# A change to a kernel

A Trainium2 kernel in raw Bass. Each change is traced through the code before it is run; then its result is given, and at the end why.

## The inputs

From the reference program:

~~~python
kernel_name = 'mk_flamingo_gated_d1_seqx_r8_4a3878'
~~~

The reference program's inputs, by name, type and shape:

~~~text
x: float32 [16, 128, 128]
ctx_1024: float32 [16, 128, 128]
g_xattn: float32 [1]
g_ffn: float32 [1]
L0_xattn_Wq: float32 [128, 128]
L0_xattn_bq: float32 [128]
L0_xattn_Wk: float32 [128, 128]
L0_xattn_bk: float32 [128]
L0_xattn_Wv: float32 [128, 128]
L0_xattn_bv: float32 [128]
L0_xattn_Wo: float32 [128, 128]
L0_xattn_bo: float32 [128]
L0_ffn_gate_w: float32 [128, 8]
L0_ffn_gate_b: float32 [8]
L0_ffn_w1: float32 [8, 128, 512]
L0_ffn_b1: float32 [8, 512]
L0_ffn_w2: float32 [8, 512, 128]
L0_ffn_b2: float32 [8, 128]
~~~

## The kernel

This version passes the check below. Parts that the changes do not touch are left out, as marked.

~~~python
import numpy as np
import concourse.bass as bass
from concourse import mybir
from contextlib import ExitStack
SEQS, QLEN, D = 16, 128, 128
HEADS, HD = 16, 8
EXPERTS, HID = 8, 512
TOKENS = SEQS * QLEN
P = 128
CHUNK = 4
CT = CHUNK * QLEN
CHUNKS = SEQS // CHUNK
PAIRS = HEADS // 2
TERMS = 6
SLOTS = 8
HALVES = 2
ROWS = 64
RING = 2
NPART = 3
VW = HD + 1
VZ = 2 * VW
HC = HID // P
CAP = TOKENS + P
TILES = TOKENS // P + EXPERTS - 1
XW = D + EXPERTS
RW = 144
SCALE_AT, SHIFT_AT, TOKEN_AT = XW, XW + 1, XW + 2
# ... lines 28 to 33 stand in the diff
LATE = TILES - EARLY
FIRST_PACK = (("wk", D), ("bk", 1), ("wq", D), ("bq", 1), ("ident", P), ("bv", 1))
VALUE_PACK = (("wv", D),)
LATE_PACK = (("wo", D), ("wog", EXPERTS), ("gate_w", EXPERTS), ("centre", P), ("wo_rows", D), ("bo_col", 1),
             ("expert_no", EXPERTS), ("region", EXPERTS), ("upto", EXPERTS * EXPERTS), ("tiles_no", TILES),
             ("token_no", SEQS), ("row_no", 1), ("spare", RW))
HALF_PACK = (("identb", P), ("before", P))
ROW_PACK = (("bo", D), ("bog", EXPERTS), ("gate_b", EXPERTS), ("gates", 2))
TERM_PARTS = {"q": (0, 1, 2, 0, 1, 0), "k": (0, 0, 0, 1, 1, 2)}
def build(nc, io):
    fp32, bf16 = mybir.dt.float32, mybir.dt.bfloat16
    i32, u32 = mybir.dt.int32, mybir.dt.uint32
    ALU, ACT, AX = mybir.AluOpType, mybir.ActivationFunctionType, mybir.AxisListType
    ds = bass.ds
    rows_dram = nc.dram_tensor("rows_dram", [EXPERTS * CAP + P, RW], fp32, kind="Internal").ap()
    with ExitStack() as ctx:
        def sb(name, shape, dt=fp32):
            return ctx.enter_context(nc.sbuf_tensor(name, shape, dt))
        def sem(name):
            return ctx.enter_context(nc.semaphore(name))
        packs = {n: sb(f"{n}_pack", [P, sum(w for _, w in fields)], dt)
                 for n, fields, dt in (("first", FIRST_PACK, fp32), ("value", VALUE_PACK, fp32), ("late", LATE_PACK, fp32),
                                       ("half", HALF_PACK, bf16), ("row", ROW_PACK, fp32))}
        def field(pack, fields, name, width=None):
            at = 0
# ... lines 59 to 68 left out
        identb, before = (field("half", HALF_PACK, n) for n, _ in HALF_PACK)
# ... lines 70 to 95 left out
        probs = [sb(f"probs{u}", [P, HALVES, 2, CHUNK, P]) for u in range(2)]
        oT = [sb(f"oT{u}", [P, HALVES, P]) for u in range(2)]
# ... lines 98 to 101 left out
        logit, top, shifted, escore, hit = (sb(n, E3) for n in ("logit", "top", "shifted", "escore", "hit"))
        found = sb("found", E3, u32)
        best2 = sb("best2", [P, SEQS, 2])
        chosenb = [sb(f"chosenb{g}", [P, GROUP + 1, EXPERTS], bf16) for g in range(GROUPS)]
        apart, lead, pickno, esum, erec, w_a, w_b, weight, place = (
            sb(n, [P, SEQS]) for n in ("apart", "lead", "pickno", "esum", "erec", "w_a", "w_b", "weight", "place"))
# ... lines 108 to 114 left out
        bases, limit, limit_step = sb("bases", [P, GROUPS, EXPERTS]), sb("limit", [P, EXPERTS + 1]), sb("limit_step", [P, EXPERTS])
# ... lines 116 to 134 left out
        pairs = [ctx.enter_context(nc.psum_tensor(f"pair{i}", [P, 2 * CT], fp32)) for i in range(3)]
        act_bank, dve_bank = (ctx.enter_context(nc.psum_tensor(f"bank{i}", [P, CT], fp32)) for i in (6, 7))
        bank = [pair[:, k * CT:(k + 1) * CT] for pair in pairs for k in range(2)]
        bank += [act_bank[:, :], dve_bank[:, :]]
        pv_out = act_bank[:, 0:HALVES * P].rearrange("p (t q) -> p t q", t=HALVES)
        heads_turned = act_bank[:, 256:384]
        max_turned = act_bank[0:4 * PAIRS, 384:384 + P // 2].bitcast(bf16)
        pv_turned = dve_bank[:, 0:HALVES * P]
        projected = dve_bank[:, 256:256 + XW]
        gate_x = dve_bank[:, 392:392 + CHUNK * EXPERTS]
        ranks = dve_bank[:, 424:424 + (GROUP + 1) * EXPERTS].rearrange("p (t e) -> p t e", e=EXPERTS)
# ... lines 146 to 166 left out
        s_s2, s_exp, s_pv, s_ot, s_ott = (sem(n) for n in (
            "shifted_halves_ready", "probs_halves_ready", "pv_done", "pv_evacuated", "pv_transposed"))
        s_rs, s_norm, s_ht, s_htc, s_wo, s_x1 = (sem(n) for n in (
            "sums_inverted", "heads_normalised", "heads_transposed", "headsT_ready", "output_projected", "x1_ready"))
        s_st2, s_ag2, s_veps2, s_rstd2 = (sem(n) for n in ("x1_stats_ready", "x1_moments_ready", "x1_veps_ready", "x1_rstd_ready"))
        s_shift, s_gexp, s_oh, s_rank, s_routed = (sem(n) for n in (
            "gate_logits_shifted", "gate_exp_ready", "choice_ready", "ranks_ready", "row_places_ready"))
        s_scat, s_scat_last = sem("first_rows_scattered"), sem("last_rows_scattered")
        s_base = sem("next_group_bases_ready")
# ... lines 176 to 184 left out
        class Order:
            def __init__(self, eng, s):
                self.eng, self.sem, self.n, self.at = eng, s, 0, {}
            def after(self, ins):
                self.mark(ins, None)
                self.eng.wait_ge(self.sem, self.n)
            def mark(self, ins, what):
                self.n += 1
                ins.then_inc(self.sem, 1)
                self.at[what] = self.n
# ... lines 195 to 208 left out
        FRONT_K, FRONT_Q, FRONT_G = {2: 2, 6: 3}, {3: 2, 7: 3}, {4: 2, 8: 3}
        ROUTE, PLACE = {9: 0, 13: 1}, {11: 0}
        def items(n):
            return [n - lag if 0 <= n - lag < SEQS else None for lag in (0, LAG_MT, LAG_S2, LAG_PV, LAG_HT)]
        def pair_uses():
            for n in range(SEQS):
                q, _, s, _, _ = items(n)
                for t in range(HALVES):
                    if s is not None:
                        yield "shifted", s, t
                    if q is not None:
                        yield "score", q, t
                if n in FRONT_K:
                    yield "k", FRONT_K[n], 0
                if n in FRONT_Q:
                    yield "q", FRONT_Q[n], 0
        uses = list(pair_uses())
        home = {use: k % 3 for k, use in enumerate(uses)}
        ahead = {use: uses[k - 3] if k >= 3 else ("start", k, 0) for k, use in enumerate(uses)}
        for k, s in enumerate(range(SEQS - LAG_S2, SEQS)):
            for t, last in enumerate((("score", SEQS - 1, 0), ("shifted", SEQS - LAG_S2 - 1, 1))):
                home["shifted", s, t] = home[last]
                ahead["shifted", s, t] = ("shifted", s - 1, t) if k else last
        spare_pair = home["score", SEQS - 1, 1]
        assert sorted({home["shifted", SEQS - 1, 0], home["shifted", SEQS - 1, 1], spare_pair}) == [0, 1, 2]
        late_turned, late_projected = bank[2 * spare_pair], bank[2 * spare_pair + 1][:, 0:XW]
        late_sums = bank[2 * home["shifted", SEQS - 1, 0]][:, 0:HALVES * P].rearrange("p (t q) -> p t q", t=HALVES)
        late_heads, late_max = late_turned[:, 0:P], late_turned[0:4 * PAIRS, P:P + P // 2].bitcast(bf16)
        def front_bank(n, c):
            if c < 2:
                return bank[{"k": (0, 3), "q": (2, 5)}[n][c]]
            return bank[2 * home[n, c, 0]]
        def turned_bank(c):
            return bank[(1, 4)[c]] if c < 2 else bank[2 * home["k", c, 0] + 1]
        def value_bank(c):
            return bank[6] if c < 2 else bank[2 * home["q", c, 0] + 1]
        def group(g):
            return slice(g * GROUP, (g + 1) * GROUP)
        def out_place(t):
            if t < EARLY - 1:
                return bank[6][:, t * D:(t + 1) * D]
            return bank[5 + (t - EARLY + 1) % 2][:, 0:D]
        block = ctx.enter_context(nc.Block())
        @block.sync
        def _(sp):
            def load_x(c):
                sp.dma_start(x[:, chunk(c), 0:D], io["x"][:, chunk(c), :]).then_inc(s_xin[c], 16)
            def load_ctx(c):
                sp.dma_start(ctxT[:, c * CT:(c + 1) * CT], io["ctxT"][:, c * CT:(c + 1) * CT]).then_inc(s_cin[c], 16)
            def slots(c):
                zeros = io["zeros"].to_broadcast([2 * HD, PAIRS * CT])
                for n, slot, source in (("k", 6, io["minus"]), ("k", 7, zeros), ("q", 6, zeros), ("q", 7, zeros)):
                    sp.dma_start(stack[n][slot:P:SLOTS, c].rearrange("r g t -> r (g t)"), source).then_inc(s_slots[c], 16)
            def fill(n, c, k):
# ... lines 263 to 311 left out
            sp.wait_ge(s_scat, 16 * (SEQS - GROUP))
# ... lines 313 to 316 left out
            sp.wait_ge(s_scat_last, 16 * GROUP)
# ... lines 318 to 321 left out
        def _(pool):
# ... lines 323 to 358 left out
            def powers2(g):
                pool.wait_ge(s_veps2, g + 1)
                G.tensor_tensor(rstd2[:, group(g)], veps2[:, group(g)], power[:, group(g)], ALU.pow).then_inc(s_rstd2, 1)
            def scatter(seqs):
                for t in seqs:
                    pool.wait_ge(s_routed, t // GROUP + 1)
                    pool.indirect_dma_start(rows_dram, bass.IndirectOffsetOnAxis(ap=rowpos[:, t:t + 1], axis=0),
                                            routed[:, t, :], None).then_inc(s_scat if t < SEQS - GROUP else s_scat_last, 16)
            def split_max(n):
                pool.wait_ge(s_mx, HALVES * (n + 1))
# ... lines 369 to 434 left out
        def _(act):
# ... lines 436 to 485 left out
            def exponent(s, t):
                if t == 0:
                    wait(act, s_pv, s - 1)
                act.wait_ge(s_s2, HALVES * s + t + 1)
                A(probs[s % 2][:, t].rearrange("p h g q -> p (h g q)"), pairs[home["shifted", s, t]][:, :], ACT.Exp,
                  scale=HD ** -0.5).then_inc(s_exp, 1)
            def gate_exp(g):
                act.wait_ge(s_shift, g + 1)
                A(escore[:, group(g), :], shifted[:, group(g), :], ACT.Exp).then_inc(s_gexp, 1)
# ... lines 495 to 505 left out
            for n in range(SEQS):
# ... lines 507 to 522 left out
                    c, u = seq_of(m)
                    act.wait_ge(s_mtc, m + 1)
                    act.dma_start(qst[6:P:32, c, :, u], nmaxT[m % 2][:, :]).then_inc(s_mrow[m % 4], 16)
                if n - 1 in ROUTE:
                    gate_exp(ROUTE[n - 1])
                if s is not None:
                    exponent(s, 1)
                if n in FRONT_K:
                    high("k", FRONT_K[n])
                    turn_out(FRONT_K[n])
                if n in FRONT_Q:
                    high("q", FRONT_Q[n])
                    values(FRONT_Q[n])
            exponent(13, 0)
            act.wait_ge(s_ht, 12)
            act.wait_ge(s_mt, 16)
            copy_max(15, late_max)
            copy_heads(11, late_heads)
            exponent(13, 1)
            act.wait_ge(s_pv, 13)
            copy_sums(12)
            exponent(14, 0)
            act.wait_ge(s_pv, 14)
            copy_sums(13)
            act.wait_ge(s_ht, 13)
# ... lines 548 to 559 stand in the diff
            copy_heads(14, late_heads)
            act.wait_ge(s_ht, 16)
            copy_heads(15, late_heads)
            def copy_w1(t):
                e = act.value_load(tab[0:1, t:t + 1], min_val=0, max_val=EXPERTS - 1)
                A(w1cur[t % R], wexp[:, ds(e, 1), HC * D:WROW].rearrange("p a w -> p (a w)"), ACT.Copy).then_inc(s_w1, 1)
            def scale_rows(t):
                act.wait_ge(s_tile[t % LOADS], 16 * (t // LOADS + 1))
                wait(act, s_tt, t - R + 1)
                A(scaled[t % R], rows[t][:, 0:D], ACT.Identity, bias=rows[t][:, SHIFT_AT:SHIFT_AT + 1],
                  scale=rows[t][:, SCALE_AT:SCALE_AT + 1]).then_inc(s_z, 1)
            def turn_rows(t):
                act.wait_ge(s_tt, t + 1)
                wait(act, s_up, t - R + 1)
                A(rowsT[t % R], bank[0][:, 0:P], ACT.Copy).then_inc(s_ttc, 1)
            def relu(t):
                act.wait_ge(s_up, t + 1)
                wait(act, s_down, t - R + 1)
                for c in range(HC if t < EARLY else HC - 1):
                    ins = A(hidT[t % R][:, c, :], bank[1 + t % 2][:, c * P:(c + 1) * P], ACT.Relu,
                            bias=w1cur[t % R][:, HID + c:HID + c + 1])
                ins.then_inc(s_ra, 1)
            act.wait_ge(s_taba, 1)
# ... lines 583 to 590 stand in the diff
                    scale_rows(t + 1)
                if t < TILES:
                    turn_rows(t)
                if t > 0:
                    relu(t - 1)
                if t + 1 == EARLY:
                    scale_rows(t + 1)
        @block.vector
        def _(dve):
            order = Order(dve, s_chain)
            V = nc.vector
            V.memset(onesb[:, :], 1.0).then_inc(s_ones, 1)
            V.memset(qst[:, 0].rearrange("p g t -> p (g t)").bitcast(fp32), 0.0).then_inc(s_clear["q"], 1)
            for g in range(GROUPS):
                V.memset(chosenb[g][:, GROUP, :], 0.0)
            V.memset(done[:, EXPERTS:EXPERTS + 1], 0.0)
            V.memset(again[:, 0:EARLY], 0)
            V.memset(limit[:, EXPERTS:EXPERTS + 1], float(EXPERTS * CAP + P))
            V.memset(routed[:, :, SCALE_AT:RW], 0.0)
            def first_stats(c):
                dve.wait_ge(s_xin[c], 16)
                for b in range(c * CHUNK, (c + 1) * CHUNK):
                    ins = V.bn_stats(stats[:, b, :], x[:, b, 0:D])
                order.after(ins)
# ... lines 615 to 638 left out
            V.tensor_copy(gwc[:, :], bank[7][:, 0:EXPERTS]).then_inc(s_gwc, 1)
# ... lines 640 to 647 left out
            def first_gates():
                dve.wait_ge(s_gox, 1)
                V.tensor_copy(wog, bank[7][:, 8:16])
                dve.wait_ge(s_row, 16)
                V.tensor_copy(bog, bank[7][:, 16:24]).then_inc(s_wog, 1)
                dve.wait_ge(s_shift1, 2)
                x_gate(0, bank[7][:, 64:96])
                x_gate(1, bank[7][:, 96:128])
                dve.wait_ge(s_gates, 1)
            turned = pv_turned.rearrange("p (j w) -> p j w", w=32)[:, :, 0:VZ].rearrange("p j (r d) -> p j r d", r=2)
            def maxima(q, t):
                if t == 0:
                    wait(dve, s_nm, q - 1)
                dve.wait_ge(s_s1, HALVES * q + t + 1)
                V.reduce_max(smax[q % 2][:, :, CHUNK * t:CHUNK * (t + 1)],
                             pairs[home["score", q, t]][:, :].rearrange("p (h g k) -> p h g k", h=2, g=CHUNK), axis=AX.X)\
# ... lines 664 to 670 left out
            def second_veps(g):
                dve.wait_ge(s_ag2, GROUP * (g + 1))
                V.tensor_scalar(veps2[:, group(g)], mv2[:, group(g), 1], EPS, None, ALU.add).then_inc(s_veps2, 1)
            GE = [P, GROUP, EXPERTS]
# ... lines 675 to 678 left out
            def scale_logits(g):
                dve.wait_ge(s_rstd2, g + 1)
                of = group(g)
                order.mark(V.tensor_tensor(logit[:, of, :], routed[:, of, D:XW], wide(rstd2[:, of]), ALU.mult), "logit")
            def bias_logits(g):
                of = group(g)
                order.need("logit")
                order.mark(V.tensor_tensor(logit[:, of, :], logit[:, of, :], all_rows(gate_b), ALU.add), "logit")
            def sort_logits(g):
                order.need("logit")
                for t in range(g * GROUP, (g + 1) * GROUP):
                    ins = V.max(top[:, t, :], logit[:, t, :])
                order.mark(ins, "top")
            def shift_logits(g):
                of = group(g)
                order.need("top")
                V.tensor_tensor(shifted[:, of, :], top[:, of, :], top[:, of, 0:1].to_broadcast(GE), ALU.subtract)\
                 .then_inc(s_shift, 1)
            def find_experts(g):
                order.need("top")
                for t in range(g * GROUP, (g + 1) * GROUP):
                    ins = V.max_index(found[:, t, :], top[:, t, :], logit[:, t, :])
                order.mark(ins, "found")
            def take_best(g):
                of = group(g)
                order.need("found")
                order.mark(V.tensor_copy(best2[:, of, :], found[:, of, 0:2]), "best")
            def how_far_apart(g):
                of = group(g)
                order.need("best")
# ... lines 709 to 717 stand in the diff
                order.need("lead")
                order.mark(V.scalar_tensor_tensor(out=pickno[:, of], in0=lead[:, of], scalar=0.0, in1=best2[:, of, 0],
                                                  op0=ALU.max, op1=ALU.add), "pick")
            def mark_choice(g):
                order.need("pick")
                V.tensor_tensor(chosenb[g][:, 0:GROUP, :], all_rows(expert_no), wide(pickno[:, group(g)]), ALU.is_equal)\
# ... lines 724 to 729 stand in the diff
                order.mark(V.scalar_tensor_tensor(out=w_b[:, of], in0=lead[:, of], scalar=0.0, in1=escore[:, of, 0],
                                                  op0=ALU.is_le, op1=ALU.mult), "sums")
            def invert_sums(g):
                of = group(g)
                order.need("sums")
                V.reciprocal(erec[:, of], esum[:, of])
                order.mark(V.tensor_tensor(weight[:, of], w_a[:, of], w_b[:, of], ALU.add), "weight")
            def weigh_rows(g):
                of = group(g)
                order.need("weight")
                order.mark(V.tensor_tensor(weight[:, of], weight[:, of], erec[:, of], ALU.mult), "weight")
            def scale_rows(g):
                of = group(g)
                order.need("weight")
                order.mark(V.tensor_tensor(routed[:, of, SCALE_AT], weight[:, of], rstd2[:, of], ALU.mult), "scale")
            def shift_rows(g):
                of = group(g)
                order.need("scale")
                V.scalar_tensor_tensor(out=routed[:, of, SHIFT_AT], in0=mv2[:, of, 0], scalar=-1.0, in1=routed[:, of, SCALE_AT],
                                       op0=ALU.mult, op1=ALU.mult)
            def choose(g):
                scale_logits(g)
                bias_logits(g)
                sort_logits(g)
                shift_logits(g)
                find_experts(g)
                take_best(g)
                how_far_apart(g)
            def weigh(g):
                take_lead(g)
                pick_later(g)
                mark_choice(g)
                sum_scores(g)
                invert_sums(g)
                weigh_rows(g)
                scale_rows(g)
                shift_rows(g)
            def base(g):
                return region if g == 0 else bases[:, g, :] if g < GROUPS else limit[:, 0:EXPERTS]
            def add_bases(g):
                of = group(g)
                order.mark(V.tensor_tensor(hit[:, of, :], ranks[:, 0:GROUP, :], all_rows(base(g)), ALU.add), "hit")
                V.tensor_tensor(base(g + 1), ranks[:, GROUP, :], base(g), ALU.add).then_inc(s_base, 1)
            def keep_chosen(g):
                of = group(g)
                order.need("hit")
                order.mark(V.tensor_tensor(hit[:, of, :], hit[:, of, :], chosenb[g][:, 0:GROUP, :], ALU.mult), "hit")
            def sum_places(g):
                of = group(g)
                order.need("hit")
                order.mark(V.reduce_sum(place[:, of], hit[:, of, :], axis=AX.X), "place")
            def round_places(g):
                of = group(g)
                order.need("place")
                V.tensor_copy(rowpos[:, of], place[:, of]).then_inc(s_routed, 1)
            def to_places(g):
                add_bases(g)
                keep_chosen(g)
                sum_places(g)
                round_places(g)
            E88 = [P, EXPERTS, EXPERTS]
            def past_ends(tiles, of_each):
                shape = [P, tiles, EXPERTS]
                order.after(V.tensor_tensor(tab8[:, :, :], upto, of_each.unsqueeze(1).to_broadcast(E88), ALU.mult))
                order.after(V.reduce_sum(ends[:, :], tab8[:, :, :], axis=AX.X))
                order.after(V.tensor_tensor(past[:, 0:tiles, :], ends[:, :].unsqueeze(1).to_broadcast(shape),
                                            tiles_no[:, 0:tiles].unsqueeze(2).to_broadcast(shape), ALU.is_le))
                order.after(V.reduce_sum(tile_e[:, 0:tiles], past[:, 0:tiles, :], axis=AX.X))
                if tiles == LATE:
                    V.tensor_tensor(past_limit[:, :, :], past[:, :, :], limit_step[:, :].unsqueeze(1).to_broadcast(shape), ALU.mult)
                order.after(V.tensor_tensor(past[:, 0:tiles, :], past[:, 0:tiles, :],
                                            adjust[:, :].unsqueeze(1).to_broadcast(shape), ALU.mult))
                order.after(V.reduce_sum(tile_r[:, 0:tiles], past[:, 0:tiles, :], axis=AX.X))
            def early_counts():
                dve.wait_ge(s_base, GROUPS - 1)
                order.after(V.tensor_tensor(count_i[:, :], base(GROUPS - 1), region, ALU.subtract))
                order.after(V.tensor_scalar(count_i[:, :], count_i[:, :], 7, None, ALU.arith_shift_right))
                order.after(V.tensor_copy(full[:, :], count_i[:, :]))
                order.after(V.tensor_scalar(adjust[:, :], full[:, :], -float(P), float(CAP), ALU.mult, ALU.add))
            def early_table():
                past_ends(EARLY, full[:, :])
                V.tensor_scalar(tab[:, 0:EARLY], tile_e[0:1, 0:EARLY], float(EXPERTS - 1), None, ALU.min)
                order.after(V.tensor_scalar(tile_at[:, 0:EARLY], tiles_no[:, 0:EARLY], float(P), float(P), ALU.mult, ALU.add))
                V.tensor_tensor(tab[:, TILES:TILES + EARLY], tile_at[0:1, 0:EARLY], tile_r[0:1, 0:EARLY], ALU.add).then_inc(s_taba, 1)
            def early_done():
                order.after(V.tensor_tensor(behind[:, :], full[:, :], ends[:, :], ALU.subtract))
                order.after(V.tensor_scalar(behind[:, :], behind[:, :], float(EARLY), 0.0, ALU.add, ALU.max))
                order.after(V.tensor_tensor(done[:, 0:EXPERTS], behind[:, :], full[:, :], ALU.min))
                order.after(V.tensor_tensor(behind[:, :], done[:, 1:EXPERTS + 1], done[:, 0:EXPERTS], ALU.subtract))
                V.tensor_scalar(first_at[:, :], done[:, 0:1], float(P), float(P), ALU.mult, ALU.add)
            def late_table():
                dve.wait_ge(s_base, GROUPS)
# ... lines 822 to 838 left out
            def weighted_heads(v):
# ... lines 840 to 842 left out
                V.tensor_tensor(heads_out[:, :, :, :], turned[:, :, :, 0:HD],
                                rsum[:, :, :].unsqueeze(3).to_broadcast([P, PAIRS, 2, HD]), ALU.mult).then_inc(s_norm, 1)
# ... lines 845 to 848 left out
            for n in range(SEQS):
# ... lines 850 to 862 left out
                if g3 is not None:
                    keep_chosen(g3)
                    scale_rows(g3)
# ... lines 866 to 869 left out
                if g3 is not None:
                    sum_places(g3)
                    shift_rows(g3)
# ... lines 873 to 879 left out
                if g2 is not None:
                    sum_scores(g2)
                if g3 is not None:
                    round_places(g3)
# ... lines 884 to 889 left out
                if g2 is not None:
                    invert_sums(g2)
# ... lines 892 to 903 left out
                if n in PLACE:
                    dve.wait_ge(s_rank, PLACE[n] + 1)
# ... lines 906 to 915 left out
                if g2 is not None:
                    add_bases(g2)
                    weigh_rows(g2)
# ... lines 919 to 922 left out
            weigh_rows(1)
            moments(10)
            gather_moments(10)
            dve.wait_ge(s_rank, 2)
            add_bases(1)
            scale_rows(1)
            dve.wait_ge(s_wo, 12)
            add_x(11, late_projected)
            keep_chosen(1)
            shift_rows(1)
            moments(11)
            sum_places(1)
            gather_moments(11)
            round_places(1)
            second_veps(2)
            dve.wait_ge(s_ott, 13)
            weighted_heads(12)
            dve.wait_ge(s_ott, 14)
            weighted_heads(13)
            scale_logits(2)
            dve.wait_ge(s_wo, 13)
            add_x(12, late_projected)
            bias_logits(2)
            moments(12)
            sort_logits(2)
            gather_moments(12)
            shift_logits(2)
            find_experts(2)
            take_best(2)
            how_far_apart(2)
# ... lines 953 to 989 stand in the diff
            late_table()
            def expert_of(t):
                return dve.value_load(tab[0:1, t:t + 1], min_val=0, max_val=EXPERTS - 1)
            def copy_w1(t, e):
                wait(dve, s_up, t - R + 1)
                wait(dve, s_ra, t - R + 1)
                V.tensor_copy(w1cur[t % R], wexp[:, ds(e, 1), HC * D:WROW].rearrange("p a w -> p (a w)")).then_inc(s_w1, 1)
            def add_b2(t, e):
                dve.wait_ge(s_tile[t % LOADS], 16 * (t // LOADS + 1))
                V.tensor_tensor(result[t], rows[t][:, 0:D], b2g[:, ds(e, 1), :].rearrange("p a d -> p (a d)"), ALU.add)\
                 .then_inc(s_xb2, 1)
            def relu(t):
                dve.wait_ge(s_up, t + 1)
                dve.wait_ge(s_w1, t + 1)
                c = HC - 1
                V.tensor_scalar(hidT[t % R][:, c, :], bank[3 + t % 2][:, 0:P], w1cur[t % R][:, HID + c:HID + c + 1], 0.0,
                                ALU.add, ALU.max).then_inc(s_rv, 1)
            def add_out(t):
                dve.wait_ge(s_down, max(t + 1, EARLY - 1))
                dve.wait_ge(s_xb2, t + 1)
                V.scalar_tensor_tensor(out=result[t], in0=out_place(t), scalar=gates[:, 1:2], in1=result[t],
                                       op0=ALU.mult, op1=ALU.add).then_inc(s_res, 1)
            dve.wait_ge(s_tabb, 1)
            dve.wait_ge(s_b2g, 1)
            dve.wait_ge(s_w1, EARLY)
            AHEAD = 2
            for t in range(EARLY, EARLY + AHEAD):
# ... lines 1017 to 1031 left out
        def _(pe):
# ... lines 1033 to 1052 left out
            def keep_warm(times, where=bank[5]):
                for k in range(times):
                    M(where, onesb[:, :], onesb[:, 0:1].to_broadcast([P, CT]), start=True, stop=True)
            pe.wait_ge(s_ones, 1)
            keep_warm(WARM)
            pe.wait_ge(s_first, 16)
            project_k(0)
            keep_warm(6)
# ... lines 1061 to 1063 left out
            keep_warm(3)
            project_q(0)
            pe.wait_ge(s_late, 16)
            M(bank[7][:, 0:EXPERTS], centre, gate_w, start=True, stop=True).then_inc(s_gwp, 1)
# ... lines 1068 to 1071 left out
            M(bank[7][:, 8:16], wo_rows, gwc[:, :], start=True, stop=True)
            M(bank[7][:, 16:24], bo_col.to_broadcast([P, P]), gwc[:, :], start=True, stop=True)
            gate_of_x(0, bank[7][:, 64:96])
            pe.wait_ge(s_xn["pool"], 1)
            turn_x(1)
            keep_warm(3)
# ... lines 1078 to 1080 left out
            def pair_free(use):
                kind, k, t = ahead[use]
                if kind == "score":
                    pe.wait_ge(s_mx, HALVES * k + t + 1)
                elif kind == "shifted":
                    pe.wait_ge(s_exp, HALVES * k + t + 1)
# ... lines 1087 to 1098 left out
                else:
                    pe.wait_ge(s_rest["q"], 2)
                    pe.wait_ge(s_xtc, 2)
            def scores(q, t):
                c, u = seq_of(q)
                if q % CHUNK == 0 and t == 0:
                    for n in "kq":
                        pe.wait_ge(s_stack[n][c], ALL_STACK)
                    pe.wait_ge(s_slots[c], 64 if c else 16)
                pair_free(("score", q, t))
                out = pairs[home["score", q, t]]
                for g in range(CHUNK * t, CHUNK * (t + 1)):
                    for hp in range(2):
                        at = CT * hp + P * (g % CHUNK)
                        ins = M(out[:, at:at + P], qst[rows64(hp), c, g, u], kst[rows64(hp), c, g, u], start=True, stop=True)
                ins.then_inc(s_s1, 1)
            def shifted_scores(s, t):
                c, u = seq_of(s)
                if t == 0:
                    pe.wait_ge(s_mrow[s % 4], 16 * (s // 4 + 1))
                pair_free(("shifted", s, t))
                out = pairs[home["shifted", s, t]]
                for g in range(CHUNK * t, CHUNK * (t + 1)):
                    for hp in range(2):
                        at = CT * hp + P * (g % CHUNK)
                        ins = M(out[:, at:at + P], kst[rows64(hp), c, g, u], qst[rows64(hp), c, g, u], start=True, stop=True)
                ins.then_inc(s_s2, 1)
            def rank(g):
                pe.wait_ge(s_oh, g + 1)
                M(ranks, before, chosenb[g][:, :, :], start=True, stop=False)
                for b in range(GROUP):
                    ins = M(ranks[:, b + 1:, :], onesb[:, :], chosenb[g][:, b:b + 1, :].to_broadcast([P, GROUP - b, EXPERTS]),
                            start=False, stop=b == GROUP - 1)
                ins.then_inc(s_rank, 1)
            def weigh_values(v, pv_out=pv_out):
                pe.wait_ge(s_exp, HALVES * (v + 1))
                pe.wait_ge(s_vc, v // CHUNK + 1)
                for half in range(HALVES):
                    for r in range(2):
                        for j in range(CHUNK):
                            ins = M(pv_out[32 * j:32 * j + VZ, half, :], vall[:, v, CHUNK * half + j, VZ * r:VZ * (r + 1)],
                                    probs[v % 2][:, half, r, j, :], start=r == 0, stop=r == 1)
                ins.then_inc(s_pv, 1)
            def turn_max(m, out=max_turned):
                pe.wait_ge(s_nm, m + 1)
                T(out, nmax[m % 2][:, :, :, :].rearrange("p h s g -> p (h s g)"), identb).then_inc(s_mt, 1)
            def turn_heads(h, out=heads_turned):
                pe.wait_ge(s_norm, h + 1)
                T(out, heads_out[:, :, :, :].rearrange("p j r d -> p (j r d)"), ident).then_inc(s_ht, 1)
            def turn_sums(v):
                pe.wait_ge(s_ot, v + 1)
                for half in range(HALVES):
                    ins = T(pv_turned[:, half * P:(half + 1) * P], oT[v % 2][:, half, :], ident)
                ins.then_inc(s_ott, 1)
            def project_out(h, out=projected):
                pe.wait_ge(s_htc, h + 1)
                M(out, headsT[:, :], wox, start=True, stop=True).then_inc(s_wo, 1)
            for n in range(SEQS):
# ... lines 1157 to 1175 left out
                if n == 0:
                    pe.wait_ge(s_vc, 1)
                    project_v(1)
                    gate_of_x(1, bank[7][:, 96:128]).then_inc(s_gox, 1)
# ... lines 1180 to 1191 left out
                if v is not None or h is not None or n in FRONT_G or n in PLACE:
                    pe.wait_ge(s_vc, 2)
                    wait(pe, s_norm, n - LAG_PV)
                    wait(pe, s_x1, n - LAG_HT)
                    wait(pe, s_xg, len([k for k in FRONT_G if k < n]) + 2)
                    wait(pe, s_base, len([k for k in PLACE if k < n]))
# ... lines 1198 to 1203 left out
                if n in PLACE:
                    rank(PLACE[n])
            shifted_scores(13, 0)
            shifted_scores(13, 1)
            pe.wait_ge(s_mx, HALVES * SEQS)
            turn_max(15, late_max)
            turn_heads(11, late_heads)
            pe.wait_ge(s_ot, 12)
            pe.wait_ge(s_mtc, 15)
            pe.wait_ge(s_htc, 11)
            weigh_values(12)
            pe.wait_ge(s_norm, 12)
            pe.wait_ge(s_x1, 11)
            rank(1)
            project_out(11, late_projected)
            shifted_scores(14, 0)
            shifted_scores(14, 1)
            pe.wait_ge(s_base, 2)
            turn_sums(12)
            weigh_values(13)
            pe.wait_ge(s_mtc, 16)
            turn_heads(12, late_heads)
            turn_sums(13)
            pe.wait_ge(s_x1, 12)
            project_out(12, late_projected)
            shifted_scores(15, 0)
            turn_heads(13, late_heads)
# ... lines 1231 to 1240 stand in the diff
            turn_heads(14, late_heads)
            pe.wait_ge(s_base, 3)
            pe.wait_ge(s_norm, 15)
            turn_sums(15)
            pe.wait_ge(s_x1, 14)
            project_out(14, late_projected)
            pe.wait_ge(s_htc, 15)
            turn_heads(15, late_heads)
# ... lines 1249 to 1260 stand in the diff
                wait(pe, s_ttc, t)
                T(bank[0][:, 0:P], scaled[t % R], ident).then_inc(s_tt, 1)
            def up(t):
                pe.wait_ge(s_ttc, t + 1)
                pe.wait_ge(s_w1, t + 1)
                wait(pe, s_ra, t - 1)
                wait(pe, s_rv, t - 1 - EARLY)
                for c in range(HC):
                    out = bank[1 + t % 2][:, c * P:(c + 1) * P] if t < EARLY or c < HC - 1 else bank[3 + t % 2][:, 0:P]
                    ins = M(out, w1cur[t % R][:, c * P:(c + 1) * P], rowsT[t % R], start=True, stop=True)
                ins.then_inc(s_up, 1)
            def down(t):
                if t == EARLY:
                    pe.wait_ge(s_tabb, 1)
                e = pe.value_load(tab[0:1, t:t + 1], min_val=0, max_val=EXPERTS - 1)
                if t >= EARLY:
                    pe.wait_ge(s_res, t - 1)
                    pe.wait_ge(s_rv, t - EARLY + 1)
                pe.wait_ge(s_ra, t + 1)
                for c in range(HC):
                    ins = M(out_place(t), hidT[t % R][:, c, :], wexp[:, ds(e, 1), c * D:(c + 1) * D].rearrange("p a d -> p (a d)"),
                            start=c == 0, stop=c == HC - 1)
                ins.then_inc(s_down, 1)
            for t in range(TILES + 2):
                if t < TILES:
# ... lines 1286 to 1291 stand in the diff
           L0_xattn_Wo, L0_xattn_bo, L0_ffn_gate_w, L0_ffn_gate_b, L0_ffn_w1, L0_ffn_b1, L0_ffn_w2, L0_ffn_b2):
    import concourse.bacc as bacc
    from concourse.bass_utils import run_bass_kernel_spmd
    import ml_dtypes
    a = {k: np.asarray(v) for k, v in dict(
        x=x, ctx=ctx_1024, wq=L0_xattn_Wq, bq=L0_xattn_bq, wk=L0_xattn_Wk, bk=L0_xattn_bk, wv=L0_xattn_Wv,
        bv=L0_xattn_bv, wo=L0_xattn_Wo, bo=L0_xattn_bo, gw=L0_ffn_gate_w, gb=L0_ffn_gate_b, w1=L0_ffn_w1,
        b1=L0_ffn_b1, w2=L0_ffn_w2, b2=L0_ffn_b2, gx=g_xattn, gf=g_ffn).items()}
    def by_parity(w):
        return w.reshape(PAIRS, 2, HD, -1).transpose(1, 2, 0, 3).reshape(D, -1)
    f, e = np.float32, np.arange(EXPERTS)
    spare = np.zeros((P, RW), f)
    spare[:, TOKEN_AT] = np.full(P, TOKENS, np.int32).view(f)
    minus = np.zeros((2 * HD, PAIRS * CT), ml_dtypes.bfloat16)
    minus[0:2 * HD:4] = -1
    values = {
        "wq": by_parity(a["wq"]).T, "wk": by_parity(a["wk"]).T, "wv": a["wv"].T, "wo": a["wo"].T,
        "wog": np.zeros((D, EXPERTS), f), "wo_rows": a["wo"], "bo_col": a["bo"][:, None], "bog": np.zeros((1, EXPERTS), f),
        "centre": (np.eye(D) - np.full((D, D), 1 / D)).astype(f),
        "bq": by_parity(a["bq"]), "bk": by_parity(a["bk"]), "bv": a["bv"][:, None], "bo": a["bo"][None],
        "gates": np.concatenate([a["gx"], a["gf"]])[None], "gate_w": a["gw"], "gate_b": a["gb"][None],
        "ident": np.eye(P, dtype=f), "identb": np.eye(P, dtype=ml_dtypes.bfloat16),
        "before": np.triu(np.ones((P, P)), 1).astype(ml_dtypes.bfloat16),
        "expert_no": np.tile(e.astype(f), (P, 1)), "region": np.tile((e * CAP + P).astype(f), (P, 1)),
# ... lines 1316 to 1338 left out
~~~

## The check

Each version is built for the chip and then run in the instruction-level simulator with its race detector on. The run must end, and the outputs must be finite and agree with the reference within bounds. A version can fail by a data race, a semaphore race, a deadlock, NaN or inf, wrong values, a read of memory that it has not written, or a refusal by the build. The simulator fills memory that was never written with NaN and refuses most reads of bytes that still belong to an earlier tile. The race detector takes semaphore waits and drains, with what follows from them, as order. Queue order serves between TensorE's matmuls and transposes, except in the row-tile case below; on another engine it does not order a compute instruction's write after an earlier compute instruction's read, whatever the distance. It also counts as data races, when nothing orders them, two engines on one PSUM bank and 32-partition quadrant, reads included; two matmuls from different row tiles of one tiling mode into one bank and quadrant; and two Pool instructions in which different Q7 cores both read or both write the same 16 partitions, the cores being counted from each operand's start partition. A wait on an engine's compute instruction covers its earlier compute instructions. Most reads of SBUF or PSUM bytes last written under another tensor's name are refused, padding included.

## Change 1, to the kernel above

~~~diff
--- before.py
+++ after.py
@@ -28,6 +28,7 @@
 WROW = HID + HC * D + HC
 WARM = 10
 EPS = 1e-5
+EXP_LEAST = -87.33654475
 GROUP = CHUNK
 GROUPS = SEQS // GROUP
 EARLY = -(-((SEQS - GROUP) * QLEN - EXPERTS * (P - 1)) // P)
@@ -548,12 +549,12 @@
             copy_heads(12, late_heads)
             exponent(14, 1)
             exponent(15, 0)
+            gate_exp(2)
             exponent(15, 1)
             act.wait_ge(s_pv, 15)
             copy_sums(14)
             act.wait_ge(s_ht, 14)
             copy_heads(13, late_heads)
-            gate_exp(2)
             act.wait_ge(s_pv, 16)
             copy_sums(15, late_sums)
             act.wait_ge(s_ht, 15)
@@ -583,8 +584,7 @@
             act.wait_ge(s_wexp, 16 * EXPERTS)
             for t in range(EARLY):
                 copy_w1(t)
-                if t == 1:
-                    gate_exp(GROUPS - 1)
+            gate_exp(GROUPS - 1)
             scale_rows(0)
             for t in range(TILES + 1):
                 if t + 1 < TILES and t + 1 != EARLY:
@@ -709,9 +709,9 @@
                 order.mark(V.tensor_tensor(apart[:, of], best2[:, of, 1], best2[:, of, 0], ALU.subtract), "apart")
             def take_lead(g):
                 of = group(g)
-                dve.wait_ge(s_gexp, g + 1)
+                dve.wait_ge(s_shift, g + 1)
                 order.need("apart")
-                order.mark(V.scalar_tensor_tensor(out=lead[:, of], in0=escore[:, of, 1], scalar=0.0, in1=apart[:, of],
+                order.mark(V.scalar_tensor_tensor(out=lead[:, of], in0=shifted[:, of, 1], scalar=EXP_LEAST, in1=apart[:, of],
                                                   op0=ALU.is_gt, op1=ALU.mult), "lead")
             def pick_later(g):
                 of = group(g)
@@ -724,6 +724,7 @@
                  .then_inc(s_oh, 1)
             def sum_scores(g):
                 of = group(g)
+                dve.wait_ge(s_gexp, g + 1)
                 V.reduce_sum(esum[:, of], escore[:, of, :], axis=AX.X)
                 V.scalar_tensor_tensor(out=w_a[:, of], in0=lead[:, of], scalar=0.0, in1=escore[:, of, 1],
                                        op0=ALU.is_gt, op1=ALU.mult)
@@ -953,37 +954,37 @@
             take_lead(2)
             pick_later(2)
             mark_choice(2)
+            sum_scores(2)
+            invert_sums(2)
+            weigh_rows(2)
+            dve.wait_ge(s_rank, 3)
+            add_bases(2)
+            scale_rows(2)
+            keep_chosen(2)
+            shift_rows(2)
+            sum_places(2)
+            round_places(2)
+            early_counts()
             dve.wait_ge(s_ott, 15)
-            dve.wait_ge(s_rank, 3)
             weighted_heads(14)
-            add_bases(2)
-            sum_scores(2)
-            keep_chosen(2)
-            invert_sums(2)
-            sum_places(2)
             dve.wait_ge(s_wo, 14)
             add_x(13, late_projected)
-            weigh_rows(2)
             moments(13)
-            scale_rows(2)
             gather_moments(13)
-            shift_rows(2)
-            round_places(2)
+            early_table()
             dve.wait_ge(s_ott, 16)
             weighted_heads(15)
             dve.wait_ge(s_wo, 15)
             add_x(14, late_projected)
             moments(14)
             gather_moments(14)
-            early_counts()
+            early_done()
             dve.wait_ge(s_wo, 16)
             add_x(15, late_projected)
             moments(SEQS - 1)
             gather_moments(SEQS - 1)
             second_veps(GROUPS - 1)
-            early_table()
             choose(GROUPS - 1)
-            early_done()
             weigh(GROUPS - 1)
             dve.wait_ge(s_rank, GROUPS)
             to_places(GROUPS - 1)
@@ -1231,10 +1232,10 @@
             shifted_scores(15, 1)
             pe.wait_ge(s_ot, 14)
             weigh_values(14)
+            pe.wait_ge(s_norm, 14)
+            rank(2)
             weigh_values(15, late_sums)
-            pe.wait_ge(s_norm, 14)
             turn_sums(14)
-            rank(2)
             pe.wait_ge(s_x1, 13)
             project_out(13, late_projected)
             pe.wait_ge(s_htc, 14)
@@ -1249,12 +1250,8 @@
             pe.wait_ge(s_x1, 15)
             project_out(15, late_projected)
             pe.wait_ge(s_ot, 16)
-            pe.wait_ge(s_veps2, GROUPS)
-            keep_warm(12, bank[2 * home["shifted", SEQS - 1, 0]])
             pe.wait_ge(s_x1, SEQS)
-            pe.wait_ge(s_routed, GROUPS - 1)
-            rank(GROUPS - 1)
-            keep_warm(5, bank[2 * home["shifted", SEQS - 1, 0]])
+            keep_warm(8, bank[2 * home["shifted", SEQS - 1, 0]])
             pe.wait_ge(s_wexp, 16 * EXPERTS)
             def turn_rows(t):
                 pe.wait_ge(s_z, t + 1)
@@ -1286,6 +1283,8 @@
                     turn_rows(t)
                 if 0 < t <= TILES:
                     up(t - 1)
+                if t == 1:
+                    rank(GROUPS - 1)
                 if t >= 2:
                     down(t - 2)
 def kernel(x, ctx_1024, g_xattn, g_ffn, L0_xattn_Wq, L0_xattn_bq, L0_xattn_Wk, L0_xattn_bk, L0_xattn_Wv, L0_xattn_bv,
~~~

### Trace

1. The diff, in order.
- A constant `EXP_LEAST` is added.
- ACT: `gate_exp(2)` moves ahead of `exponent(15, 1)`, and `gate_exp(GROUPS - 1)` moves behind all EARLY copies (`s_shift`, `s_gexp`, `escore`).
- DVE `take_lead`: waits on `s_shift` and reads `shifted`. `sum_scores` gains the `s_gexp` wait.
- DVE tail: group 2's routing moves ahead of `weighted_heads(14)`. `early_counts`, `early_table` and `early_done` move earlier (`ranks` in bank 7, `bases`, `tab`, `s_taba`).
- PE tail: `s_norm` 14 and `rank(2)` move ahead of `weigh_values(15, late_sums)` and `turn_sums(14)`.
- PE end: the waits `s_veps2` 4 and `s_routed` 3 go, and `rank(3)` moves into the tile loop at t == 1, after `up(0)`.

2. Does the new lead test mean the same? The old one was escore[1] > 0, the new one is shifted[1] > -87.33654475. That is about the log of the smallest normal fp32, so both separate a vanished second score from a live one. `shifted` is written by `shift_logits(g)`, which increments `s_shift`. `dve.wait_ge(s_shift, g + 1)` covers that write on the same engine. Both tensor inputs are [P, 4] SBUF operands from partition 0, which is legal. Values agree for ordinary inputs.

3. Is `escore` read before it is written? `take_lead` and `pick_later` no longer touch it. `sum_scores` begins with `dve.wait_ge(s_gexp, g + 1)`, and its reads of `escore` for `esum`, `w_a` and `w_b` all follow that wait. This is covered.

4. Can moving `gate_exp(2)` cause a cycle? ACT reaches it after `exponent(15, 0)`, which needs `s_s2` 31 and `s_pv` 14. PE gives these with `shifted_scores(15, 0)` and `weigh_values(13)`. `gate_exp(2)` then waits for `s_shift` 3, from `shift_logits(2)`. On DVE that stands behind `weighted_heads(13)` (`s_ott` 14) and `add_x(12)` (`s_wo` 13). PE issues `turn_sums(13)` and `project_out(12)` before `shifted_scores(15, 0)`. DVE is then free to supply `s_shift` 3, so no cycle arises.

5. DVE next waits for `s_rank` 3. PE's `rank(2)` needs `s_oh` 3, from `mark_choice(2)`, which is ahead of that wait. It also needs `s_norm` 14, from `weighted_heads(13)`, also ahead. `weigh_values(14)` before it needs `s_exp` 30, already issued by ACT ahead of `gate_exp(2)`. The chain is live.

6. Which bank does `rank(2)` write, and who reads it? `ranks = dve_bank[:, 424:...]`, so bank 7, 128 partitions. Before it, the DVE readers of bank 7 are:
- `weighted_heads(13)`, closed by `pe.wait_ge(s_norm, 14)`;
- `add_bases(1)`, closed by `pe.wait_ge(s_base, 2)`, printed before `turn_sums(12)`.

The `add_x` calls printed in the tail read `late_projected`, which is not in bank 7. The write itself is safe.

7. What follows `rank(2)` on bank 7? The new PE order is:
- `pe.wait_ge(s_norm, 14)`
- `rank(2)`
- `weigh_values(15, late_sums)`
- `turn_sums(14)`
- `pe.wait_ge(s_x1, 13)`, `project_out(13, late_projected)`, `pe.wait_ge(s_htc, 14)`
- `turn_heads(14, late_heads)`
- `pe.wait_ge(s_base, 3)`

`turn_sums(14)` writes `pv_turned[:, half * P:(half + 1) * P]`, and `pv_turned = dve_bank[:, 0:HALVES * P]`: bank 7 again, columns 0 to 255, all four quadrants. Meanwhile DVE, after `dve.wait_ge(s_rank, 3)`, runs `add_bases(2)`. Its two instructions read `ranks[:, 0:GROUP, :]` and `ranks[:, GROUP, :]`, and the second gives `s_base` 3.

8. Does anything make `turn_sums(14)` wait for those reads?
- Its own wait is `pe.wait_ge(s_ot, v + 1)`, thus `s_ot` 15, from ACT's `copy_sums(14)`. In front of that ACT has `gate_exp(2)` (`s_shift` 3), `exponent(15, 1)` (`s_s2` 32) and `act.wait_ge(s_pv, 15)`. `s_shift` 3 comes from `shift_logits(2)`, ahead of `add_bases(2)`, so it cannot order it. `s_pv` 15 is from `weigh_values(14)`, before `rank(2)`.
- `weigh_values(15, late_sums)` waits for `s_exp` 32 and `s_vc`. `s_exp` 32 depends on ACT and PE work only, beyond that same `s_shift` 3.
- The body of `copy_sums` is left out. It fills `oT[0]` for 14, whose earlier reader is `turn_sums(12)`.
- `s_base` 3 is waited for only after `turn_heads(14)`, two bank uses too late.

No printed wait joins `add_bases(2)` to `turn_sums(14)`.

9. Did the earlier order need that wait? There `turn_sums(14)` came before `rank(2)`, DVE reached `add_bases(2)` only after `s_ott` 15 and `s_rank` 3, and the next bank 7 writer, `turn_sums(15)`, stood behind `pe.wait_ge(s_base, 3)`. The swap puts a bank 7 writer between rank and that wait. Different columns do not help: the Trainium skill's PSUM page says a TensorE write and a VectorE read on one bank and quadrant collide whichever bytes are touched. `add_bases(2)` also follows `sum_scores(2)`, which needs `gate_exp(2)`, so in time it may run next to `weigh_values(15)` and `turn_sums(14)`.

10. Remaining places. `rank(3)` at t == 1 writes bank 7 after `s_base` 3. `turn_heads(15)` waited `s_norm` 16, so `weighted_heads(15)` has read. EARLY is ceil(520 / 128) = 5. The loop uses bank 0, banks 1 to 4 and, in `out_place`, banks 5 and 6, never 7. Liveness: `turn_rows(0)` and `turn_rows(1)` need `s_z`, behind ACT's `gate_exp(3)`, which needs only `s_shift` 4 from `choose(3)`. `s_oh` 4 comes before DVE's `s_gexp` 4 wait. No cycle.

11. `keep_warm(8, ...)` writes the `late_sums` bank, and `pe.wait_ge(s_ot, 16)` closes ACT's read. `early_table` uses `full` from `early_counts`, which follows `add_bases(2)`, and `early_done` reads `ends` behind `order.after`. These hold.

12. Weighing: the values and the liveness appear sound. The one open place is bank 7 between `add_bases(2)` (DVE read) and `turn_sums(14)` (PE write), unordered by any printed semaphore. A race detector that counts two engines on one bank and quadrant should report it. The only doubt is an unseen wait in `copy_sums`. The forecast is a data race.

Verdict before the run: it fails with a data race (chance of passing: 6 in 100).

### Result

The version failed with a data race.

~~~text
PsumBankConflict: PSUM bank conflict (core 0): PE WRITE(bank7) and the earlier DVE READ(bank7) both use PSUM bank 7, partitions 0-31, and nothing orders them: the earlier instruction is DVE instruction #251 and engine PE is only synchronized with DVE instructions through #243.
Prior Instruction I-2056 : DVE TensorTensor out=[dt.float32@bases_set+24:[[32, 128], [1, 8]]] in=[dt.float32@bank7_set+456:[[512, 128], [1, 8]], dt.float32@bases_set+16:[[32, 128], [1, 8]]] op=AluOpType.add  update:S[next_group_bases_ready]++1
Current Instruction I-4203 :  PE Matmult wait:S[pv_evacuated]>=15 out=[dt.float32@bank7_set:[[512, 128], [1, 128]]] in=[dt.float32@first_pack_set+258:[[387, 128], [1, 128]], dt.float32@oT0_set:[[256, 128], [1, 128]]] start_tensor_calc=True stop_tensor_calc=True is_transpose=True tile_size=(128, 128) tile_position=(0, 0) 
~~~

## Trying a fix

Steps 7 to 9 found it. DVE #251 is the second instruction of `add_bases(2)`: it reads `ranks[:, GROUP, :]` at 456 and gives `s_base` 3. PE's write is `turn_sums(14)`, with `pv_evacuated` 15 but DVE known only through #243. It must wait for `s_base` 3.

~~~diff
--- before.py
+++ after.py
@@ -1236,4 +1236,5 @@
             rank(2)
             weigh_values(15, late_sums)
+            pe.wait_ge(s_base, 3)
             turn_sums(14)
             pe.wait_ge(s_x1, 13)
~~~

`s_base` 3 comes with the last read of group 2's ranks, so the wait closes both reads of `add_bases(2)`. That needs `rank(2)` and `gate_exp(2)`, neither behind the new wait, so no cycle arises. `add_bases(3)` raises the count only after `rank(3)`, later on PE. The later wait for 3 becomes redundant but harmless. The remaining risk is a second fault in left-out lines, perhaps from the earlier `s_taba`. Chance of passing: 87 in 100.

The patched version passed the check.

The run confirms that `pe.wait_ge(s_base, 3)` ahead of `turn_sums(14)` cures the fault, and the outputs agree; the patched version was not run on a chip. It keeps every part of change 1 and gives up the overlap of `turn_sums(14)` with the group 2 adds. The later wait for 3 is left redundant. "It must wait" is too strong: putting `rank(2)` back behind `turn_sums(14)` is another place to mend, which was not run.

## Why change 1 failed

The deciding rule is in the message and the Trainium skill's PSUM page: two engines that use one bank and quadrant at once collide whatever the columns, and the message reports a pair that nothing orders.

On a chip an overlap raises `PSUM_COLLISION` and can corrupt the read. Whether the timing meets there is not run.

The trace in hindsight. The forecast was right, and by the real cause. Steps 7 and 8 decided it, and step 9 correctly named what the old order had protected.

Step 8 left one doubt, the left-out body of `copy_sums`. The message settles it: PE is synchronized with DVE only through #243. That fits `mark_choice(2)`, known through `s_oh` 3, with the second add eight DVE instructions later. Step 8 is wrong that `s_exp` 32 depends on ACT and PE work only: `shifted_scores(15, 1)` also stands behind the DVE row maxima and the Pool's `split_max`. Those come before `add_bases(2)`, so its conclusion stands. In step 3, "no longer" fits `take_lead` alone, since `pick_later` never read `escore`. Step 5 passes over DVE's wait for `s_gexp` 3 in `sum_scores(2)`, which the chain of step 4 supplies.

DVE #251 stands behind the waits for `s_gexp` 3 and `s_rank` 3, so the failing run had already passed the points that steps 4 and 5 ask about. It did not settle the values of step 2 or the later places of steps 10 and 11. The patched version ran to the end with outputs that agree, which bears these out for these inputs; no run tested each hunk alone.

To carry over. When a write is moved ahead of another write to the same PSUM bank and quadrant, check that a reader of the moved result on another engine is ordered before that next write, even if the columns differ. A wait that stood between the moved write and its old successor may now come too late.
